# A change to a kernel

A Trainium2 kernel in Tile. Each change is traced through the code before it is run; then its result is given, and at the end why.

## The inputs

From the reference program:

~~~python
kernel_name = 'mk_adj_resnorm_d1_adj_512_9267eb'
def setup_inputs(seed: int = 0):
    np.random.seed(seed)
    _w = jnp.asarray
    def _rec_inputs():
        import jax
        import jax.numpy as jnp
        _gk = jax.random.key(seed)
        x = -0.0002928 + 1 * jax.random.normal(jax.random.fold_in(_gk, 1), (16, 1024, 512), jnp.float32)
        _w = (1.0 + jnp.arange(1024, dtype=jnp.float32)) ** -0.5
        _w = _w / _w.mean()
        _pij = jnp.clip(0.00390625 * _w[:, None] * _w[None, :], 0.0, 1.0)
        _a = jax.random.uniform(jax.random.fold_in(_gk, 2), (1024, 1024)) < _pij
        _af = _a.astype(jnp.float32)
        adj = _af
        return x, adj
    x, adj = _rec_inputs()
    def _L0_gnn_setup():
        import jax, jax.numpy as jnp
        import numpy as np
        B, N, D, H = (4, 2048, 512, 8)
        HD = D // H
        key = jax.random.key(seed)
        ks = jax.random.split(key, 10)
        x = jax.random.normal(ks[0], (B, N, D), dtype=jnp.float32)
        adj = (jax.random.uniform(ks[1], (N, N)) < 0.1).astype(jnp.float32)
        s = 1.0 / np.sqrt(D)
        Wq = jax.random.normal(ks[2], (D, D), dtype=jnp.float32) * s
        Wk = jax.random.normal(ks[3], (D, D), dtype=jnp.float32) * s
        Wv = jax.random.normal(ks[4], (D, D), dtype=jnp.float32) * s
        Wo = jax.random.normal(ks[5], (D, D), dtype=jnp.float32) * s
        bq = jnp.zeros((D,), jnp.float32)
        bk = jnp.zeros((D,), jnp.float32)
        bv = jnp.zeros((D,), jnp.float32)
        bo = jnp.zeros((D,), jnp.float32)
        return {'x': x, 'adj': adj, 'Wq': Wq, 'bq': bq, 'Wk': Wk, 'bk': bk, 'Wv': Wv, 'bv': bv, 'Wo': Wo, 'bo': bo}
    _L0_gnn_all = _L0_gnn_setup()
    _L0_gnn_in = {k: v for k, v in _L0_gnn_all.items() if k in ('Wq', 'bq', 'Wk', 'bk', 'Wv', 'bv', 'Wo', 'bo', )}
    del _L0_gnn_all
    return {
        "x": x,
        "adj": adj,
        "L0_gnn_Wq": _L0_gnn_in["Wq"],
        "L0_gnn_bq": _L0_gnn_in["bq"],
        "L0_gnn_Wk": _L0_gnn_in["Wk"],
        "L0_gnn_bk": _L0_gnn_in["bk"],
        "L0_gnn_Wv": _L0_gnn_in["Wv"],
        "L0_gnn_bv": _L0_gnn_in["bv"],
        "L0_gnn_Wo": _L0_gnn_in["Wo"],
        "L0_gnn_bo": _L0_gnn_in["bo"],
    }
~~~

## The kernel

This version passes the check below. Parts that the changes do not touch are left out, as marked.

~~~python
from contextlib import ExitStack
import concourse.bass as bass
import concourse.tile as tile
from concourse import mybir
from concourse.bass import ds, ts
from concourse.masks import make_identity
from concourse._compat import with_exitstack
F32 = mybir.dt.float32
BF16 = mybir.dt.bfloat16
I32 = mybir.dt.int32
AF = mybir.ActivationFunctionType
OP = mybir.AluOpType
AX = mybir.AxisListType
HEADS = 8
EPS = 1e-5
NEG = 1e9
LIMIT = 28.0
OWN = (7, 3, 3, 1, 1, 2, 2, 2)
BLOCKS = (5, 2, 1, 2, 2, 1, 1, 1)
DEGREE = (80, 16, 16, 16, 16, 16, 16, 16)
AHEAD = 8
KG_BUFS, QG_BUFS, QT_BUFS, PV_BUFS = 9, 5, 3, 6
NO_ROW = 65536.0
LAZY = 7
ROWS = 3
EARLY = 14
LEAD_IN = 34
EDGES_FROM = (-32, -16, -12, -8, -4, 0, 5, 10)
PRODUCT = 0.86
SUM = 0.87
TRANSPOSE = 0.44
LEAD_SHARE = 3.45
P = 128
def tile_general(tc, ident, W, bias_qk, bo_bc, x, adj, out):
    nc = tc.nc
    B, N, D = x.shape
    HD = D // HEADS
    NPAIR = D // P
    NT = N // P
    HALF = N // 2
    scale = 1.0 / HD ** 0.5
    with tc.tile_pool(name="gwork", bufs=1) as work, tc.tile_pool(name="gsmall", bufs=2) as small, \
            tc.tile_pool(name="gpsum", bufs=1, space=bass.MemoryType.PSUM) as psum:
        neg_half = work.tile([P, 1], F32, name="g_neg_half")
        nc.gpsimd.memset(neg_half, -0.5)
        with tc.For_i(0, B, 1) as b:
            xs = work.tile([P, NT, D], F32, name="g_x")
            nc.sync.dma_start(xs, x[ds(b, 1), :, :].rearrange("o (t p) d -> p (o t) d", p=P))
            xT = work.tile([P, NPAIR, N], F32, name="g_xT")
            for c in range(NPAIR):
                p = psum.tile([P, 2, HALF], F32, tag="g_big", name=f"g_pxT_{c}", bufs=3)
# ... lines 52 to 54 left out
            v = work.tile([P, NT, D], F32, name="g_v")
            for t in range(NT):
                p = psum.tile([P, 2, HALF], F32, tag="g_big", name=f"g_pv_{t}", bufs=3)
# ... lines 58 to 60 left out
            oT = work.tile([P, NPAIR, N], F32, name="g_oT")
            for hp in range(NPAIR):
                qk = []
                for i, name in enumerate("qk"):
                    p = psum.tile([P, 2, HALF], F32, tag="g_big", name=f"g_p{name}_{hp}", bufs=3)
# ... lines 66 to 71 left out
                    s = work.tile([P, N], F32, tag=f"g_{name}T", name=f"g_{name}T_{hp}")
# ... lines 73 to 79 left out
                for qt in range(NT):
                    m = work.tile([P, N], F32, tag="g_m", name=f"g_m_{hp}_{qt}", bufs=2)
                    nc.sync.dma_start(m, adj[ds(qt * P, P), :])
                    nc.gpsimd.tensor_scalar(m, m, -1.0, NEG, op0=OP.add, op1=OP.mult)
                    av = psum.tile([P, P], F32, tag="g_av", name=f"g_av_{hp}_{qt}")
                    for h in range(2):
                        sc = psum.tile([P, 2, HALF], F32, tag="g_big", name=f"g_sc_{hp}_{qt}_{h}", bufs=3)
# ... lines 87 to 90 left out
                        e = work.tile([P, N], F32, tag="g_e", name=f"g_e_{hp}_{qt}_{h}", bufs=2)
                        st = small.tile([P, 3], F32, name="g_st")
# ... lines 93 to 99 left out
                        pt = psum.tile([P, 2, HALF], F32, tag="g_big", name=f"g_pt_{hp}_{qt}_{h}", bufs=3)
                        for t in range(NT):
                            nc.tensor.transpose(pt[:, t // 4, ts(t % 4, P)], e[:, ts(t, P)], ident)
                        eT = work.tile([P, NT, P], F32, tag="g_eT", name=f"g_eT_{hp}_{qt}_{h}", bufs=2)
# ... lines 104 to 110 left out
            for t in range(NT):
                p = psum.tile([P, 2, HALF], F32, tag="g_big", name=f"g_po_{t}", bufs=3)
# ... lines 113 to 117 left out
                stats = small.tile([P, nc.vector.BN_STATS_DIM], F32, name="g_stats")
                mv = small.tile([P, nc.vector.BN_AGGR_DIM], F32, name="g_mv")
                nc.vector.bn_stats(stats, y)
                nc.vector.bn_aggr(mv, stats)
                rstd = small.tile([P, 1], F32, name="g_rstd")
# ... lines 123 to 141 left out
):
    nc = tc.nc
    B, N, D = x.shape
    HD = D // HEADS
    NPAIR = D // P
    NT = N // P
    HALF = N // 2
    HD2 = D // 2
    scale = 1.0 / HD ** 0.5
    assert N == 1024 and D == 512 and HD == 64 and max(BLOCKS) <= NT
    NS = sum(BLOCKS)
    NB = NS + sum(OWN)
    first = [sum(BLOCKS[:t]) for t in range(NT)]
    own = [sum(OWN[:t]) for t in range(NT)]
    const = ctx.enter_context(tc.tile_pool(name="const", bufs=1))
    ident = const.tile([P, P], F32, name="ident")
    make_identity(nc, ident)
    W = {}
    for name in "qkvo":
        W[name] = const.tile([P, NPAIR, D], F32, name=f"w{name}")
    weights = dict(q=wq, k=wk, v=wv, o=wo)
    bias_qk = const.tile([P, 2 * NPAIR], F32, name="bias_qk")
    bo_bc = const.tile([P, D], F32, name="bo_bc")
    flag = const.tile([1, 1], I32, name="flag")
    def broadcast(t, v):
        nc.scalar.dma_start(t, bass.AP(tensor=v.tensor, offset=v.offset, ap=[[0, P], [1, D]]))
    def load_w(name):
        nc.scalar.dma_start(W[name], weights[name].rearrange("(c p) e -> p c e", p=P))
    with ExitStack() as main:
        one = main.enter_context(tc.tile_pool(name="one", bufs=1))
        work = main.enter_context(tc.tile_pool(name="work", bufs=1))
        small = main.enter_context(tc.tile_pool(name="small", bufs=4))
        psum = main.enter_context(tc.tile_pool(name="psum", bufs=1, space=bass.MemoryType.PSUM))
        dram = main.enter_context(tc.tile_pool(name="dram", bufs=1, space=bass.MemoryType.DRAM))
        def fill_psum(name):
            return psum.tile([P, HALF], F32, tag="fill", name=name, bufs=6)
        neg_half = one.tile([P, 1], F32, name="neg_half")
        nc.gpsimd.memset(neg_half, -0.5)
        neg_one = one.tile([P, 1], F32, name="neg_one")
        nc.gpsimd.memset(neg_one, -1.0)
        mean = one.tile([P, 1], F32, name="mean")
        nc.gpsimd.memset(mean, 1.0 / N)
        place = one.tile([P, N], F32, name="place")
        nc.gpsimd.iota(place, pattern=[[1, N]], base=1, channel_multiplier=0, allow_small_or_imprecise_dtypes=True)
        placed = one.tile([P, max(BLOCKS)], F32, name="placed")
        nc.gpsimd.iota(placed, pattern=[[P, max(BLOCKS)]], base=1, channel_multiplier=1, allow_small_or_imprecise_dtypes=True)
        query = one.tile([P, NT], F32, name="query")
        nc.gpsimd.iota(query, pattern=[[P, NT]], base=0, channel_multiplier=1, allow_small_or_imprecise_dtypes=True)
        before = one.tile([P, P], F32, name="before")
        bq_bc = one.tile([P, D], F32, name="bq_bc")
        bk_norm = one.tile([P, 1], F32, name="bk_norm")
        sums = one.tile([P, NS, P], F32, name="sums")
        key_row = one.tile([P, NB], I32, name="key_row")
        query_row = one.tile([P, NS], I32, name="query_row")
        absent = one.tile([P, NB - NS], F32, name="absent")
        check = one.tile([P, 2 * NT], F32, name="check")
        gmax = one.tile([P, 2 * B], F32, name="gmax")
        kv_rows = [dram.tile([N + 1, 2 * D], F32, name=f"kv_rows_{i}") for i in range(ROWS)]
        q_rows = [dram.tile([N, D], F32, name=f"q_rows_{i}") for i in range(ROWS)]
        zero = work.tile([1, D], F32, tag="mean", name="zero", bufs=1)
        nc.gpsimd.memset(zero, 0.0)
        bias_rows = one.tile([2 * NPAIR, P], F32, name="bias_rows")
        bv_rows = one.tile([NPAIR, P], F32, name="bv_rows")
        def loads():
            load_w("q")
            broadcast(bq_bc, bq)
            nc.vector.tensor_scalar(bq_bc, bq_bc, scale, None, op0=OP.mult)
            yield
            load_w("k")
            load_w("v")
            yield
            load_w("o")
            nc.vector.tensor_scalar(before, place[:, 0:P], -1.0, query[:, 0:1], op0=OP.add, op1=OP.is_gt)
            yield
            for i in range(ROWS):
                nc.scalar.dma_start(kv_rows[i][N:N + 1, 0:D], zero)
            broadcast(bo_bc, bo)
            yield
            nc.scalar.dma_start(bias_rows[0:NPAIR, :], bq.rearrange("(c p) -> c p", p=P))
            nc.scalar.dma_start(bias_rows[NPAIR:, :], bk.rearrange("(c p) -> c p", p=P))
            nc.scalar.dma_start(bv_rows, bv.rearrange("(c p) -> c p", p=P))
        def bias_setup():
            bk_bc = work.tile([P, D], F32, tag="y", name="bk_bc", bufs=5)
            broadcast(bk_bc, bk)
            yield
            n8 = small.tile([P, HEADS], F32, name="bk_norms")
            nc.vector.tensor_tensor(bk_bc, bk_bc, bk_bc, op=OP.mult)
            nc.vector.tensor_reduce(n8, bk_bc.rearrange("p (h d) -> p h d", d=HD), axis=AX.X, op=OP.add)
            nc.vector.tensor_reduce(bk_norm, n8, axis=AX.X, op=OP.max)
            yield
            pb = fill_psum("pb")
            nc.tensor.transpose(pb[:, 0:2 * NPAIR], bias_rows, ident[:2 * NPAIR, :2 * NPAIR])
            nc.tensor.transpose(pb[:, 2 * NPAIR:3 * NPAIR], bv_rows, ident[:NPAIR, :NPAIR])
            yield
            nc.vector.tensor_copy(bias_qk, pb[:, 0:2 * NPAIR])
            bv_col = one.tile([P, NPAIR], F32, name="bv_col")
            nc.vector.tensor_copy(bv_col, pb[:, 2 * NPAIR:3 * NPAIR])
            bvb = work.tile([P, NPAIR, P], F32, tag="y", name="bvb", bufs=5)
            nc.vector.tensor_copy(bvb, bv_col[:, :, None].to_broadcast([P, NPAIR, P]))
            yield
            pb = fill_psum("pb3")
            for c in range(NPAIR):
                nc.tensor.matmul(pb, bvb[:, c, :], W["o"][:, c, :], start=(c == 0), stop=(c == NPAIR - 1))
            yield
            nc.vector.tensor_tensor(bo_bc, pb, bo_bc, op=OP.add)
        now, plan, urgent = [0], {}, []
        def later(k, fn):
            plan.setdefault(now[0] + k, []).append(fn)
        def edges(t):
            nb, J, K = BLOCKS[t], DEGREE[t], OWN[t]
            a = work.tile([P, N], F32, tag="adj", name=f"a_{t}", bufs=2)
            nc.sync.dma_start(a, adj[ds(t * P, P), :])
            v = work.tile([P, N], F32, tag="adj", name=f"codes_{t}", bufs=2)
            nc.gpsimd.tensor_tensor(v, a, place[:, 0:N], op=OP.mult)
            st = small.tile([P, 4], F32, name="est")
            deg, end, lim, off = (st[:, i:i + 1] for i in range(4))
            kl = small.tile([P, J + 2], F32, tag=f"kl{J}", name=f"kl_{t}", bufs=2)
            kr = small.tile([P, max(OWN)], F32, tag="kr", name=f"kr_{t}", bufs=2)
            yield
            nc.scalar.activation(a, a, AF.Copy, accum_out=deg)
            nc.scalar.activation(a, a, AF.Square, bias=neg_one, scale=2.0)
# ... lines 263 to 293 left out
            of = work.tile([P, max(BLOCKS) * P], F32, tag="of", name=f"of_{t}", bufs=1)
            o, span = of[:, 0:nb * P], place[:, 0:nb * P]
            nc.vector.tensor_scalar(o, span, off, None, op0=OP.is_gt)
            nc.vector.scalar_tensor_tensor(o, span, end, o, op0=OP.is_le, op1=OP.mult)
            yield
            step = min(nb, HALF // (J + 2))
            for i0 in range(0, nb, step):
                n = min(step, nb - i0)
                g0 = first[t] + i0
                pg = fill_psum(f"pe_{t}_{i0}")
                g = pg[:, 0:n * (J + 2)].rearrange("p (n j) -> p n j", n=n)
                for i in range(n):
                    nc.tensor.matmul(g[:, i, :], of[:, ts(i0 + i, P)], kl, start=True, stop=True)
                yield
                e = small.tile([P, 2, n], F32, tag=f"ee{n}", name=f"ee_{t}_{i0}", bufs=2)
                m = work.tile([P, n, J], F32, tag="em", name=f"em_{t}_{i0}", bufs=1)
                nc.vector.tensor_tensor(e[:, 0, :], placed[:, i0:i0 + n], g[:, :, J], op=OP.subtract)
                nc.vector.tensor_tensor(
                    m, place[:, None, 0:J].to_broadcast([P, n, J]), e[:, 0, :, None].to_broadcast([P, n, J]),
                    op=OP.is_equal,
                )
# ... lines 315 to 320 left out
            for i0 in range(0, nb, 4):
                n = min(4, nb - i0)
                pt = fill_psum(f"pof_{t}_{i0}")
                for i in range(n):
                    nc.tensor.transpose(pt[:, ts(i, P)], of[:, ts(i0 + i, P)], ident)
                yield
                nc.scalar.copy(
                    sums[:, first[t] + i0:first[t] + i0 + n, :], pt[:, 0:n * P].rearrange("p (n q) -> p n q", n=n)
                )
        X, XT, KV, VSUM, NRM, Y, OT, PS = {}, {}, {}, {}, {}, {}, {}, {}
        set_up = {}
        def load_x(b, t):
            if b < B:
                X[b, t] = work.tile([P, D], F32, tag="x", name=f"x_{b}_{t}", bufs=3)
                nc.sync.dma_start(X[b, t], x[b, ds(t * P, P), :])
        def transpose_x(b, t):
            def pe():
                xs = X.pop((b, t))
                p = fill_psum(f"pxT_{b}_{t}")
                for c in range(NPAIR):
                    nc.tensor.transpose(p[:, ts(c, P)], xs[:, ts(c, P)], ident)
                def out():
                    XT[b, t] = work.tile([P, D], F32, tag="xT", name=f"xT_{b}_{t}", bufs=4)
                    nc.scalar.copy(XT[b, t], p)
                    n = b * NT + t + 3
                    load_x(n // NT, n % NT)
                later(1, out)
            return [(TRANSPOSE, pe)]
        def product(name, lhs, w, out):
            def unit(c):
                if c == 0:
                    PS[name] = fill_psum(name)
                p = PS[name]
                nc.tensor.matmul(p, lhs()[:, ts(c, P)], w[:, c, :], start=(c == 0), stop=(c == NPAIR - 1))
                if c == NPAIR - 1:
                    del PS[name]
                    later(1, lambda: out(p))
            return [(PRODUCT, lambda c=c: unit(c)) for c in range(NPAIR)]
        def norm(b, t, i, s):
            if t == 0 and i == 0:
                NRM[b] = work.tile([P, 2, NT, HEADS], F32, tag="nrm", name=f"nrm_{b}", bufs=2)
            for h in range(HEADS):
                sq = work.tile([P, HD], F32, tag="sq", name=f"sq_{b}_{t}_{i}_{h}", bufs=2)
                nc.scalar.activation(sq, s[:, ts(h, HD)], AF.Square, accum_out=NRM[b][:, i, t, h:h + 1])
        def front(b, t):
            def out_q(p):
                assert gathered[0] >= NB * (b - ROWS + 1)
                q = work.tile([P, D], F32, tag="q", name=f"q_{b}_{t}", bufs=2)
                nc.vector.scalar_tensor_tensor(q, p, scale, bq_bc, op0=OP.mult, op1=OP.add)
                nc.sync.dma_start(q_rows[b % ROWS][ds(t * P, P), :], q)
                later(1, lambda: norm(b, t, 0, q))
            def out_k(p):
                kv = work.tile([P, 2 * D], F32, tag="kv", name=f"kv_{b}_{t}", bufs=3)
                KV[b, t] = kv
                nc.scalar.copy(kv[:, 0:D], p)
                later(1, lambda: norm(b, t, 1, kv[:, 0:D]))
            def out_v(p):
                kv = KV[b, t]
                XT.pop((b, t))
                nc.scalar.copy(kv[:, D:], p)
                nc.sync.dma_start(kv_rows[b % ROWS][ds(t * P, P), :], kv)
                later(1, add_v)
                if t == NT - 1:
                    later(2, mean_v)
            def add_v():
                if t == 1:
                    VSUM[b] = work.tile([P, D], F32, tag="vsum", name=f"vsum_{b}", bufs=1)
                    nc.vector.tensor_tensor(VSUM[b], KV.pop((b, 0))[:, D:], KV.pop((b, 1))[:, D:], op=OP.add)
                elif t > 1:
                    nc.vector.tensor_tensor(VSUM[b], VSUM[b], KV.pop((b, t))[:, D:], op=OP.add)
            def mean_v():
                urgent.append(mean_pe)
            def mean_pe():
                p = fill_psum(f"pm_{b}")
                nc.tensor.matmul(p[0:1, :], mean, VSUM.pop(b), start=True, stop=True)
                def out():
                    m = work.tile([1, D], F32, tag="mean", name=f"mean_{b}", bufs=1)
                    nc.scalar.copy(m, p[0:1, :])
                    nc.sync.dma_start(kv_rows[b % ROWS][N:N + 1, D:], m)
                    set_up[b] = True
                    nrm = NRM.pop(b)
                    for i in range(2):
                        nc.vector.tensor_reduce(
                            gmax[:, i * B + b:i * B + b + 1], nrm[:, i, :, :], axis=AX.XY, op=OP.max
                        )
                later(1, out)
            def lhs():
                return XT[b, t]
            units = []
            units += product(f"pq_{b}_{t}", lhs, W["q"], out_q)
            units += product(f"pk_{b}_{t}", lhs, W["k"], out_k)
            units += product(f"pv_{b}_{t}", lhs, W["v"], out_v)
            n = b * NT + t + 2
            if n < B * NT:
                units += transpose_x(n // NT, n % NT)
            return units
        loaded = {}
        def load_y(b, t):
            Y[b, t] = work.tile([P, D], F32, tag="y", name=f"y_{b}_{t}", bufs=5)
            loaded[b, t] = now[0]
            nc.sync.dma_start(Y[b, t], x[b, ds(t * P, P), :])
            later(2, lambda: nc.gpsimd.tensor_tensor(Y[b, t], Y[b, t], bo_bc, op=OP.add))
        def finish(b, t):
            def out(p):
                OT.pop((b, t))
                y = Y[b, t]
                st = small.tile([P, 5], F32, name="stats", bufs=6)
                nc.vector.scalar_tensor_tensor(y, p, 1.0, y, op0=OP.mult, op1=OP.add, accum_out=st[:, 0:1])
                def centre():
                    nc.vector.tensor_scalar(st[:, 1:2], st[:, 0:1], -1.0 / D, None, op0=OP.mult)
                def spread():
                    sq = work.tile([P, D], F32, tag="ysq", name=f"ysq_{b}_{t}", bufs=1)
                    nc.scalar.activation(sq, y, AF.Square, bias=st[:, 1:2], accum_out=st[:, 2:3])
                def root():
                    nc.gpsimd.tensor_scalar(st[:, 2:3], st[:, 2:3], 1.0 / D, EPS, op0=OP.mult, op1=OP.add)
                    nc.gpsimd.tensor_tensor(st[:, 3:4], st[:, 2:3], neg_half, op=OP.pow)
                    nc.gpsimd.tensor_tensor(st[:, 4:5], st[:, 3:4], st[:, 1:2], op=OP.mult)
                def norm_out():
                    nc.scalar.activation(y, y, AF.Identity, bias=st[:, 4:5], scale=st[:, 3:4])
                    nc.sync.dma_start(out_ap[b, ds(t * P, P), :], y)
                    del Y[b, t]
                later(1, centre)
                later(1, spread)
                later(2, root)
                later(4, norm_out)
            out_ap = out_dram
            return product(f"po_{b}_{t}", lambda: OT[b, t], W["o"], out)
        KG, QG, PV, PSUM, QT = {}, {}, {}, {}, {}
        blocks = [(b, t, i) for b in range(B) for t in range(NT) for i in range(OWN[t] + BLOCKS[t])]
        def gather(n):
            b, t, i = blocks[n]
            if i == 0:
                QT[b, t] = work.tile([P, D], F32, tag="qt", name=f"qt_{b}_{t}", bufs=QT_BUFS)
                nc.sync.dma_start(QT[b, t], q_rows[b % ROWS][ds(t * P, P), :])
            if i < OWN[t]:
                g = NS + own[t] + i
            else:
                g = first[t] + i - OWN[t]
                QG[n] = work.tile([P, D], F32, tag="qg", name=f"qg_{n}", bufs=QG_BUFS)
                nc.gpsimd.indirect_dma_start(
                    out=QG[n], out_offset=None, in_=q_rows[b % ROWS],
                    in_offset=bass.IndirectOffsetOnAxis(ap=query_row[:, g:g + 1], axis=0),
                )
            KG[n] = work.tile([P, 2 * D], F32, tag="kvg", name=f"kvg_{n}", bufs=KG_BUFS)
            nc.gpsimd.indirect_dma_start(
                out=KG[n], out_offset=None, in_=kv_rows[b % ROWS],
                in_offset=bass.IndirectOffsetOnAxis(ap=key_row[:, g:g + 1], axis=0),
                bounds_check=N, oob_is_err=False,
            )
        S = {}
        QK = {}
        def products(n):
            b, t, i = blocks[n]
            if i < OWN[t]:
                q = QT[b, t] if i < OWN[t] - 1 else QT.pop((b, t))
            else:
                q = QG.pop(n)
            QK[n] = work.tile([P, D], F32, tag="qk", name=f"qk_{n}", bufs=2)
            nc.vector.tensor_tensor(QK[n], q, KG[n][:, 0:D], op=OP.mult)
        def scores(n):
            S[n] = small.tile([P, HEADS], F32, tag="s", name=f"s_{n}", bufs=4)
            nc.vector.tensor_reduce(S[n], QK.pop(n).rearrange("p (h d) -> p h d", d=HD), axis=AX.X, op=OP.add)
        def exponentials(n):
            b, t, i = blocks[n]
            if i == 0:
                PV[n] = work.tile([P, D + HEADS], F32, tag="pv0", name=f"pv_{n}", bufs=2)
            else:
                PV[n] = work.tile([P, D + HEADS], F32, tag="pv", name=f"pv_{n}", bufs=PV_BUFS)
            bias = absent[:, own[t] + i:own[t] + i + 1] if i < OWN[t] else 0.0
            nc.scalar.activation(PV[n][:, D:], S.pop(n), AF.Exp, bias=bias)
        def by_act(n):
            b, t, i = blocks[n]
            return 0 < i < OWN[t] or (b == B - 1 and n % 2 == 0)
        def weigh(n):
            v, pv = KG.pop(n), PV[n]
            if by_act(n):
                for h in range(HEADS):
                    nc.scalar.activation(
                        pv[:, ts(h, HD)], v[:, ds(D + h * HD, HD)], AF.Copy, scale=pv[:, D + h:D + h + 1]
                    )
                return
            nc.vector.tensor_tensor(
                pv[:, 0:D].rearrange("p (h d) -> p h d", d=HD),
                v[:, D:].rearrange("p (h d) -> p h d", d=HD),
                pv[:, D:, None].to_broadcast([P, HEADS, HD]), op=OP.mult,
            )
        def add_own(n):
            b, t, i = blocks[n]
            pv = PV.pop(n)
            if i == 0:
                PV[b, t] = pv
            else:
                nc.vector.tensor_tensor(PV[b, t], PV[b, t], pv, op=OP.add)
        def add_up(n):
            b, t, i = blocks[n]
            i -= OWN[t]
            if i == 0:
                PSUM[b, t] = psum.tile([P, 2, HALF], F32, tag="sum", name=f"sum_{b}_{t}", bufs=1)
            m, pv = sums[:, first[t] + i, :], PV.pop(n)
            kw = dict(start=(i == 0), stop=(i == BLOCKS[t] - 1))
            nc.tensor.matmul(PSUM[b, t][:, 0, 0:HD2], m, pv[:, 0:HD2], **kw)
            nc.tensor.matmul(PSUM[b, t][:, 1, 0:HD2 + HEADS], m, pv[:, HD2:], **kw)
        def normalise(b, t):
            s, pv = PSUM.pop((b, t)), PV.pop((b, t))
            o = work.tile([P, D], F32, tag="o", name=f"o_{b}_{t}", bufs=2)
            r = small.tile([P, HEADS], F32, tag="rden", name=f"rden_{b}_{t}", bufs=2)
# ... lines 527 to 534 left out
            def transpose():
                p = fill_psum(f"poT_{b}_{t}")
                for c in range(NPAIR):
                    nc.tensor.transpose(p[:, ts(c, P)], o[:, ts(c, P)], ident)
                def out():
                    OT[b, t] = work.tile([P, D], F32, tag="oT", name=f"oT_{b}_{t}", bufs=LAZY + 2)
                    nc.scalar.copy(OT[b, t], p)
                    later(1, lambda: done.append((b, t)))
                later(1, out)
            later(1, lambda: urgent.append(transpose))
        def guard():
            g = small.tile([P, 4], F32, name="g")
# ... lines 547 to 554 left out
            m = small.tile([4, 1], F32, name="gm")
# ... lines 556 to 560 left out
            r = small.tile([1, 8], F32, name="r")
# ... lines 562 to 576 left out
        done, gathered = [], [0]
        for i in range(KG_BUFS):
            nc.gpsimd.memset(work.tile([P, 2 * D], F32, tag="kvg", name=f"kvg_first_{i}", bufs=KG_BUFS), 0.0)
        total = len(blocks)
        prep = {}
        for t in range(NT):
            prep.setdefault(EDGES_FROM[t], []).append(edges(t))
        prep.setdefault(8 - LEAD_IN, []).append(bias_setup())
        preps = [loads()]
        prep.setdefault((B - 1) * NB, []).append(guard())
        with tc.manual_schedule():
            fronts = transpose_x(0, 0) + transpose_x(0, 1)
            for b in range(B):
                for t in range(NT):
                    fronts += front(b, t)
            fronts_time = sum(u[0] for u in fronts)
            batch_time = fronts_time / B
            finishing, last_finish = [], -LEAD_IN
# ... lines 595 to 598 left out
            while n < total or plan or urgent or done or finishing:
                now[0] = n
                if n < 0:
                    share = LEAD_SHARE if n > -LEAD_IN else TRANSPOSE * 1.5
                elif n % NB == 0:
                    left = sum(u[0] for u in fronts)
                    goal = fronts_time - (n // NB + 2 + EARLY / NB) * batch_time
                    share = (max(0.0, left - goal) + NT * NPAIR * PRODUCT + NS * SUM) / NB
                while gathered[0] < min(n + AHEAD + 1, total) and blocks[gathered[0]][0] in set_up:
                    gather(gathered[0])
                    gathered[0] += 1
                if 0 <= n + 3 < total:
                    exponentials(n + 3)
                if 0 <= n + 4 < total:
                    products(n + 4)
                if 0 <= n + 1 < total and not by_act(n + 1):
                    weigh(n + 1)
                if 0 <= n < total and blocks[n][2] < OWN[blocks[n][1]]:
                    add_own(n)
                if 0 <= n + 4 < total:
                    scores(n + 4)
                if 1 <= n <= total and (n == total or blocks[n][2] == 0):
                    normalise(*blocks[n - 1][:2])
                for fn in plan.pop(n, ()):
# ... lines 623 to 633 left out
                while credit > 0 or urgent:
# ... lines 635 to 640 left out
                    units = finishing or fronts
                    if not units:
                        if urgent:
                            urgent.pop(0)()
                            continue
                        break
                    cost, fn = units.pop(0)
                    fn()
                    credit -= cost
                    first_unit = False
                credit = min(credit, share)
                preps += prep.pop(n, [])
                preps = [g for g in preps if next(g, True) is None]
                n += 1
    word = nc.values_load(
        flag[0:1, 0:1], min_val=0, max_val=1, skip_runtime_bounds_check_because="the guard writes 0 or 1"
    )
    with tc.If(word > 0):
        tile_general(tc, ident, W, bias_qk, bo_bc, x, adj, out)
_INS = ['x', 'adj', 'L0_gnn_Wq', 'L0_gnn_bq', 'L0_gnn_Wk', 'L0_gnn_bk', 'L0_gnn_Wv', 'L0_gnn_bv', 'L0_gnn_Wo', 'L0_gnn_bo']
_OUTS = [((16, 1024, 512), 'float32')]
def kernel(**inputs):
    import numpy as _np
    import concourse.bacc as _bacc
    import concourse.tile as _tile
    from concourse import mybir as _mybir
    from concourse.bass_utils import run_bass_kernel_spmd as _run
    nc = _bacc.Bacc("TRN2", target_bir_lowering=False, num_devices=1)
    arrays, args = {}, []
    for name in _INS:
        a = _np.ascontiguousarray(inputs[name])
        arrays[f"in_{name}_dram"] = a
        args.append(nc.dram_tensor(f"in_{name}_dram", a.shape, _mybir.dt.from_np(a.dtype), kind="ExternalInput").ap())
    for i, (shape, dtype) in enumerate(_OUTS):
        dt = _mybir.dt.from_np(_np.dtype(dtype))
        args.append(nc.dram_tensor(f"out_{i}_dram", shape, dt, kind="ExternalOutput").ap())
    with _tile.TileContext(nc) as tc:
        kernel_body(tc, *args)
    r = _run(nc, [arrays], core_ids=[0])
    got = tuple(r.results[0][f"out_{i}_dram"] for i in range(len(_OUTS)))
    return got[0]
~~~

## The check

Each version is built for the chip and then run in the instruction-level simulator with its race detector on. The run must end, and the outputs must be finite and agree with the reference within bounds. A version can fail by a data race, a semaphore race, a deadlock, NaN or inf, wrong values, a read of memory that it has not written, or a refusal by the build. The simulator fills memory that was never written with NaN and refuses most reads of bytes that still belong to an earlier tile. Tile gives a tile its slot at its first write; tiles of one tag take their slots in the order in which the code first writes them, while other ready work may be reordered; a deadlock over slots is found when the kernel is built.

## Change 1, to the kernel above

~~~diff
--- before.py
+++ after.py
@@ -19,9 +19,9 @@
 BLOCKS = (5, 2, 1, 2, 2, 1, 1, 1)
 DEGREE = (80, 16, 16, 16, 16, 16, 16, 16)
 AHEAD = 8
-KG_BUFS, QG_BUFS, QT_BUFS, PV_BUFS = 9, 5, 3, 6
+KG_BUFS, QG_BUFS, QT_BUFS, PV_BUFS = 8, 4, 3, 5
 NO_ROW = 65536.0
-LAZY = 7
+LAZY = 2
 ROWS = 3
 EARLY = 14
 LEAD_IN = 34
@@ -31,7 +31,7 @@
 TRANSPOSE = 0.44
 LEAD_SHARE = 3.45
 P = 128
-def tile_general(tc, ident, W, bias_qk, bo_bc, x, adj, out):
+def tile_general(tc, ident, W, wk, wv, bias_qk, bo_bc, x, adj, out):
     nc = tc.nc
     B, N, D = x.shape
     HD = D // HEADS
@@ -41,6 +41,10 @@
     scale = 1.0 / HD ** 0.5
     with tc.tile_pool(name="gwork", bufs=1) as work, tc.tile_pool(name="gsmall", bufs=2) as small, \
             tc.tile_pool(name="gpsum", bufs=1, space=bass.MemoryType.PSUM) as psum:
+        W = dict(W)
+        for name, w in (("k", wk), ("v", wv)):
+            W[name] = work.tile([P, NPAIR, D], F32, name=f"g_w{name}")
+            nc.sync.dma_start(W[name], w.rearrange("(c p) e -> p c e", p=P))
         neg_half = work.tile([P, 1], F32, name="g_neg_half")
         nc.gpsimd.memset(neg_half, -0.5)
         with tc.For_i(0, B, 1) as b:
@@ -157,16 +161,15 @@
     ident = const.tile([P, P], F32, name="ident")
     make_identity(nc, ident)
     W = {}
-    for name in "qkvo":
+    for name in "qo":
         W[name] = const.tile([P, NPAIR, D], F32, name=f"w{name}")
-    weights = dict(q=wq, k=wk, v=wv, o=wo)
     bias_qk = const.tile([P, 2 * NPAIR], F32, name="bias_qk")
     bo_bc = const.tile([P, D], F32, name="bo_bc")
     flag = const.tile([1, 1], I32, name="flag")
     def broadcast(t, v):
         nc.scalar.dma_start(t, bass.AP(tensor=v.tensor, offset=v.offset, ap=[[0, P], [1, D]]))
-    def load_w(name):
-        nc.scalar.dma_start(W[name], weights[name].rearrange("(c p) e -> p c e", p=P))
+    def load_w(t, w):
+        nc.scalar.dma_start(t, w.rearrange("(c p) e -> p c e", p=P))
     with ExitStack() as main:
         one = main.enter_context(tc.tile_pool(name="one", bufs=1))
         work = main.enter_context(tc.tile_pool(name="work", bufs=1))
@@ -174,7 +177,7 @@
         psum = main.enter_context(tc.tile_pool(name="psum", bufs=1, space=bass.MemoryType.PSUM))
         dram = main.enter_context(tc.tile_pool(name="dram", bufs=1, space=bass.MemoryType.DRAM))
         def fill_psum(name):
-            return psum.tile([P, HALF], F32, tag="fill", name=name, bufs=6)
+            return psum.tile([P, HALF], F32, tag="fill", name=name, bufs=4)
         neg_half = one.tile([P, 1], F32, name="neg_half")
         nc.gpsimd.memset(neg_half, -0.5)
         neg_one = one.tile([P, 1], F32, name="neg_one")
@@ -190,6 +193,10 @@
         before = one.tile([P, P], F32, name="before")
         bq_bc = one.tile([P, D], F32, name="bq_bc")
         bk_norm = one.tile([P, 1], F32, name="bk_norm")
+        B11, B21, B22, T1, T2, T3, T4 = (
+            one.tile([P, 2, D], F32, name=name) for name in ("b11", "b21", "b22", "t1", "t2", "t3", "t4")
+        )
+        B12 = [None]
         sums = one.tile([P, NS, P], F32, name="sums")
         key_row = one.tile([P, NB], I32, name="key_row")
         query_row = one.tile([P, NS], I32, name="query_row")
@@ -198,19 +205,29 @@
         gmax = one.tile([P, 2 * B], F32, name="gmax")
         kv_rows = [dram.tile([N + 1, 2 * D], F32, name=f"kv_rows_{i}") for i in range(ROWS)]
         q_rows = [dram.tile([N, D], F32, name=f"q_rows_{i}") for i in range(ROWS)]
-        zero = work.tile([1, D], F32, tag="mean", name="zero", bufs=1)
+        zero = work.tile([1, D], F32, tag="q", name="zero", bufs=2)
         nc.gpsimd.memset(zero, 0.0)
         bias_rows = one.tile([2 * NPAIR, P], F32, name="bias_rows")
         bv_rows = one.tile([NPAIR, P], F32, name="bv_rows")
         def loads():
-            load_w("q")
+            load_w(W["q"], wq)
             broadcast(bq_bc, bq)
             nc.vector.tensor_scalar(bq_bc, bq_bc, scale, None, op0=OP.mult)
             yield
-            load_w("k")
-            load_w("v")
-            yield
-            load_w("o")
+            B12[0] = work.tile([P, 2, D], F32, tag="kv", name="b12", bufs=5)
+            load_w(B11, wk[0:HD2, :])
+            load_w(B21, wk[HD2:D, :])
+            load_w(B12[0], wv[0:HD2, :])
+            load_w(B22, wv[HD2:D, :])
+            yield
+            load_w(W["o"], wo)
+            yield
+            nc.vector.tensor_tensor(T1, B12[0], B11, op=OP.subtract)
+            yield
+            nc.vector.tensor_tensor(T2, B22, T1, op=OP.subtract)
+            nc.vector.tensor_tensor(T3, B22, B12[0], op=OP.subtract)
+            nc.vector.tensor_tensor(T4, B21, T2, op=OP.subtract)
+            yield
             nc.vector.tensor_scalar(before, place[:, 0:P], -1.0, query[:, 0:1], op0=OP.add, op1=OP.is_gt)
             yield
             for i in range(ROWS):
@@ -221,7 +238,7 @@
             nc.scalar.dma_start(bias_rows[NPAIR:, :], bk.rearrange("(c p) -> c p", p=P))
             nc.scalar.dma_start(bv_rows, bv.rearrange("(c p) -> c p", p=P))
         def bias_setup():
-            bk_bc = work.tile([P, D], F32, tag="y", name="bk_bc", bufs=5)
+            bk_bc = work.tile([P, D], F32, tag="y", name="bk_bc", bufs=4)
             broadcast(bk_bc, bk)
             yield
             n8 = small.tile([P, HEADS], F32, name="bk_norms")
@@ -236,7 +253,7 @@
             nc.vector.tensor_copy(bias_qk, pb[:, 0:2 * NPAIR])
             bv_col = one.tile([P, NPAIR], F32, name="bv_col")
             nc.vector.tensor_copy(bv_col, pb[:, 2 * NPAIR:3 * NPAIR])
-            bvb = work.tile([P, NPAIR, P], F32, tag="y", name="bvb", bufs=5)
+            bvb = work.tile([P, NPAIR, P], F32, tag="y", name="bvb", bufs=4)
             nc.vector.tensor_copy(bvb, bv_col[:, :, None].to_broadcast([P, NPAIR, P]))
             yield
             pb = fill_psum("pb3")
@@ -249,9 +266,9 @@
             plan.setdefault(now[0] + k, []).append(fn)
         def edges(t):
             nb, J, K = BLOCKS[t], DEGREE[t], OWN[t]
-            a = work.tile([P, N], F32, tag="adj", name=f"a_{t}", bufs=2)
+            a = work.tile([P, N], F32, tag="kv", name=f"a_{t}", bufs=5)
             nc.sync.dma_start(a, adj[ds(t * P, P), :])
-            v = work.tile([P, N], F32, tag="adj", name=f"codes_{t}", bufs=2)
+            v = work.tile([P, N], F32, tag="kv", name=f"codes_{t}", bufs=5)
             nc.gpsimd.tensor_tensor(v, a, place[:, 0:N], op=OP.mult)
             st = small.tile([P, 4], F32, name="est")
             deg, end, lim, off = (st[:, i:i + 1] for i in range(4))
@@ -297,6 +314,7 @@
             nc.vector.scalar_tensor_tensor(o, span, end, o, op0=OP.is_le, op1=OP.mult)
             yield
             step = min(nb, HALF // (J + 2))
+            assert step * J <= D
             for i0 in range(0, nb, step):
                 n = min(step, nb - i0)
                 g0 = first[t] + i0
@@ -306,7 +324,7 @@
                     nc.tensor.matmul(g[:, i, :], of[:, ts(i0 + i, P)], kl, start=True, stop=True)
                 yield
                 e = small.tile([P, 2, n], F32, tag=f"ee{n}", name=f"ee_{t}_{i0}", bufs=2)
-                m = work.tile([P, n, J], F32, tag="em", name=f"em_{t}_{i0}", bufs=1)
+                m = work.tile([P, D], F32, tag="w", name=f"em_{t}_{i0}", bufs=1)[:, 0:n * J].rearrange("p (n j) -> p n j", n=n)
                 nc.vector.tensor_tensor(e[:, 0, :], placed[:, i0:i0 + n], g[:, :, J], op=OP.subtract)
                 nc.vector.tensor_tensor(
                     m, place[:, None, 0:J].to_broadcast([P, n, J]), e[:, 0, :, None].to_broadcast([P, n, J]),
@@ -327,7 +345,7 @@
                 nc.scalar.copy(
                     sums[:, first[t] + i0:first[t] + i0 + n, :], pt[:, 0:n * P].rearrange("p (n q) -> p n q", n=n)
                 )
-        X, XT, KV, VSUM, NRM, Y, OT, PS = {}, {}, {}, {}, {}, {}, {}, {}
+        X, XT, SX, KV, VSUM, NRM, Y, OT, PS = {}, {}, {}, {}, {}, {}, {}, {}, {}
         set_up = {}
         def load_x(b, t):
             if b < B:
@@ -344,8 +362,18 @@
                     nc.scalar.copy(XT[b, t], p)
                     n = b * NT + t + 3
                     load_x(n // NT, n % NT)
+                    if t % 2 and (b, t) != (0, 1):
+                        later(1, combine)
+                def combine():
+                    s = [work.tile([P, HD2], F32, tag=f"s{i}", name=f"s{i}_{b}_{t}", bufs=1 + i // 4) for i in (1, 2, 3, 4)]
+                    x0, x1 = XT[b, t - 1], XT[b, t]
+                    nc.vector.tensor_tensor(s[0], x1[:, 0:HD2], x1[:, HD2:D], op=OP.add)
+                    nc.vector.tensor_tensor(s[2], x0[:, 0:HD2], x1[:, 0:HD2], op=OP.subtract)
+                    nc.vector.tensor_tensor(s[1], s[0], x0[:, 0:HD2], op=OP.subtract)
+                    nc.vector.tensor_tensor(s[3], x0[:, HD2:D], s[1], op=OP.subtract)
+                    SX[b, t // 2] = s
                 later(1, out)
-            return [(TRANSPOSE, pe)]
+            return [(TRANSPOSE, pe, None)]
         def product(name, lhs, w, out):
             def unit(c):
                 if c == 0:
@@ -355,46 +383,53 @@
                 if c == NPAIR - 1:
                     del PS[name]
                     later(1, lambda: out(p))
-            return [(PRODUCT, lambda c=c: unit(c)) for c in range(NPAIR)]
+            return [(PRODUCT, lambda c=c: unit(c), None) for c in range(NPAIR)]
         def norm(b, t, i, s):
             if t == 0 and i == 0:
                 NRM[b] = work.tile([P, 2, NT, HEADS], F32, tag="nrm", name=f"nrm_{b}", bufs=2)
             for h in range(HEADS):
                 sq = work.tile([P, HD], F32, tag="sq", name=f"sq_{b}_{t}_{i}_{h}", bufs=2)
                 nc.scalar.activation(sq, s[:, ts(h, HD)], AF.Square, accum_out=NRM[b][:, i, t, h:h + 1])
-        def front(b, t):
-            def out_q(p):
+        def pair(b, j):
+            tt = 2 * j, 2 * j + 1
+            R = {}
+            def new_kv(i):
+                KV[b, tt[i]] = work.tile([P, 2 * D], F32, tag="kv", name=f"kv_{b}_{tt[i]}", bufs=5)
+                return KV[b, tt[i]]
+            def out_q(i, p):
                 assert gathered[0] >= NB * (b - ROWS + 1)
-                q = work.tile([P, D], F32, tag="q", name=f"q_{b}_{t}", bufs=2)
+                q = work.tile([P, D], F32, tag="q", name=f"q_{b}_{tt[i]}", bufs=2)
                 nc.vector.scalar_tensor_tensor(q, p, scale, bq_bc, op0=OP.mult, op1=OP.add)
-                nc.sync.dma_start(q_rows[b % ROWS][ds(t * P, P), :], q)
-                later(1, lambda: norm(b, t, 0, q))
-            def out_k(p):
-                kv = work.tile([P, 2 * D], F32, tag="kv", name=f"kv_{b}_{t}", bufs=3)
-                KV[b, t] = kv
+                nc.sync.dma_start(q_rows[b % ROWS][ds(tt[i] * P, P), :], q)
+                later(1, lambda: norm(b, tt[i], 0, q))
+            def out_k(i, p):
+                kv = new_kv(i)
                 nc.scalar.copy(kv[:, 0:D], p)
-                later(1, lambda: norm(b, t, 1, kv[:, 0:D]))
-            def out_v(p):
-                kv = KV[b, t]
-                XT.pop((b, t))
-                nc.scalar.copy(kv[:, D:], p)
-                nc.sync.dma_start(kv_rows[b % ROWS][ds(t * P, P), :], kv)
-                later(1, add_v)
-                if t == NT - 1:
-                    later(2, mean_v)
+                later(1, lambda: norm(b, tt[i], 1, kv[:, 0:D]))
+            def out_v(i, p):
+                nc.scalar.copy(KV[b, tt[i]][:, D:], p)
+                send(i)
+            def send(i):
+                kv = KV[b, tt[i]]
+                nc.sync.dma_start(kv_rows[b % ROWS][ds(tt[i] * P, P), :], kv)
+                R["sent"] = R.get("sent", 0) + 1
+                if R["sent"] == 2:
+                    later(1, add_v)
+                    if j == NT // 2 - 1:
+                        later(2, lambda: urgent.append(mean_pe))
             def add_v():
-                if t == 1:
+                kv = [KV.pop((b, t))[:, D:] for t in tt]
+                if j == 0:
                     VSUM[b] = work.tile([P, D], F32, tag="vsum", name=f"vsum_{b}", bufs=1)
-                    nc.vector.tensor_tensor(VSUM[b], KV.pop((b, 0))[:, D:], KV.pop((b, 1))[:, D:], op=OP.add)
-                elif t > 1:
-                    nc.vector.tensor_tensor(VSUM[b], VSUM[b], KV.pop((b, t))[:, D:], op=OP.add)
-            def mean_v():
-                urgent.append(mean_pe)
+                    nc.vector.tensor_tensor(VSUM[b], kv[0], kv[1], op=OP.add)
+                else:
+                    for v in kv:
+                        nc.vector.tensor_tensor(VSUM[b], VSUM[b], v, op=OP.add)
             def mean_pe():
                 p = fill_psum(f"pm_{b}")
                 nc.tensor.matmul(p[0:1, :], mean, VSUM.pop(b), start=True, stop=True)
                 def out():
-                    m = work.tile([1, D], F32, tag="mean", name=f"mean_{b}", bufs=1)
+                    m = work.tile([1, D], F32, tag="q", name=f"mean_{b}", bufs=2)
                     nc.scalar.copy(m, p[0:1, :])
                     nc.sync.dma_start(kv_rows[b % ROWS][N:N + 1, D:], m)
                     set_up[b] = True
@@ -404,19 +439,82 @@
                             gmax[:, i * B + b:i * B + b + 1], nrm[:, i, :, :], axis=AX.XY, op=OP.max
                         )
                 later(1, out)
-            def lhs():
-                return XT[b, t]
+            def lhs(i):
+                return lambda: XT[b, tt[i]]
+            q0, q1 = (product(f"pq_{b}_{tt[i]}", lhs(i), W["q"], lambda p, i=i: out_q(i, p)) for i in range(2))
+            n = b * NT + 2 * j + 2
+            xt = [u for t in (n, n + 1) if t < B * NT for u in transpose_x(t // NT, t % NT)]
+            if (b, j) == (0, 0):
+                def plain(i, name, top, bottom, out):
+                    def unit(c):
+                        if c == 0:
+                            PS[name] = fill_psum(name)
+                        w = top() if c < 2 else bottom
+                        nc.tensor.matmul(PS[name], XT[b, tt[i]][:, ts(c, P)], w[:, c % 2, :], start=(c == 0), stop=(c == 3))
+                        if c == 3:
+                            p = PS.pop(name)
+                            later(1, lambda: out(i, p))
+                    return [(PRODUCT, lambda c=c: unit(c), None) for c in range(NPAIR)]
+                units = q0 + q1 + xt
+                for i in range(2):
+                    units += plain(i, f"pk_{i}", lambda: B11, B21, out_k)
+                for i in range(2):
+                    units += plain(i, f"pv_{i}", lambda: B12[0], B22, out_v)
+                return units
+            def a(i, h):
+                return XT[b, tt[i]][:, ts(h, HD2)]
+            def unit(bank, tag, left, right, first, after, *needs):
+                def pe():
+                    if first:
+                        R[bank] = psum.tile(
+                            [P, HALF], F32, tag=tag, name=f"p{bank}_{b}_{j}", bufs=4 if tag == "fill" else 2
+                        )
+                    l = left()
+                    for c in range(2):
+                        nc.tensor.matmul(
+                            R[bank], l[:, ts(c, P)], right[:, c, :], start=(first and c == 0), stop=(c == 1),
+                            skip_group_check=True,
+                        )
+                    if after:
+                        later(1, after)
+                return [(2 * PRODUCT, pe, lambda: all(k in R for k in needs) and (b, j) in SX)]
+            def temp(name):
+                R[name] = work.tile([P, D], F32, tag=name, name=f"{name}_{b}_{j}", bufs=1)
+                return R[name]
+            def out_e():
+                nc.scalar.copy(temp("e"), R["x"])
+            def out_w():
+                nc.vector.tensor_tensor(temp("w"), R["y"], R["e"], op=OP.add)
+            def out_g():
+                nc.vector.tensor_tensor(temp("g"), R["y"], R["e"], op=OP.add)
+            def out_k1():
+                kv = KV[b, tt[1]]
+                nc.vector.tensor_tensor(kv[:, 0:D], R["y"], R["e"], op=OP.add)
+                send(1)
+                later(1, lambda: norm(b, tt[1], 1, kv[:, 0:D]))
+            def out_v1():
+                nc.vector.tensor_tensor(new_kv(1)[:, D:], R["z"], R["g"], op=OP.add)
+                R["v1"] = True
+            def out_v0():
+                nc.vector.tensor_tensor(KV[b, tt[0]][:, D:], R["z"], R["w"], op=OP.add)
+                send(0)
+            def s(i):
+                return lambda: SX[b, j][i - 1]
             units = []
-            units += product(f"pq_{b}_{t}", lhs, W["q"], out_q)
-            units += product(f"pk_{b}_{t}", lhs, W["k"], out_k)
-            units += product(f"pv_{b}_{t}", lhs, W["v"], out_v)
-            n = b * NT + t + 2
-            if n < B * NT:
-                units += transpose_x(n // NT, n % NT)
+            units += unit("x", "fill", lambda: a(0, 0), B11, True, out_e)
+            units += unit("y", "yz", s(2), T2, True, out_w)
+            units += q0
+            units += unit("x", "fill", lambda: a(0, 1), B21, False, lambda: out_k(0, R["x"]), "e")
+            units += unit("y", "yz", s(3), T3, False, out_g, "w")
+            units += unit("z", "yz", s(1), T1, True, lambda: later(1, out_v1))
+            units += xt
+            units += q1
+            units += unit("y", "yz", lambda: a(1, 1), T4, False, out_k1, "g")
+            units += unit("z", "yz", s(4), B22, False, out_v0, "v1")
             return units
         loaded = {}
         def load_y(b, t):
-            Y[b, t] = work.tile([P, D], F32, tag="y", name=f"y_{b}_{t}", bufs=5)
+            Y[b, t] = work.tile([P, D], F32, tag="y", name=f"y_{b}_{t}", bufs=4)
             loaded[b, t] = now[0]
             nc.sync.dma_start(Y[b, t], x[b, ds(t * P, P), :])
             later(2, lambda: nc.gpsimd.tensor_tensor(Y[b, t], Y[b, t], bo_bc, op=OP.add))
@@ -490,7 +588,7 @@
             nc.scalar.activation(PV[n][:, D:], S.pop(n), AF.Exp, bias=bias)
         def by_act(n):
             b, t, i = blocks[n]
-            return 0 < i < OWN[t] or (b == B - 1 and n % 2 == 0)
+            return 0 < i < OWN[t] or ((b == B - 1 or i >= OWN[t]) and n % 2 == 0)
         def weigh(n):
             v, pv = KG.pop(n), PV[n]
             if by_act(n):
@@ -587,8 +685,8 @@
         with tc.manual_schedule():
             fronts = transpose_x(0, 0) + transpose_x(0, 1)
             for b in range(B):
-                for t in range(NT):
-                    fronts += front(b, t)
+                for j in range(NT // 2):
+                    fronts += pair(b, j)
             fronts_time = sum(u[0] for u in fronts)
             batch_time = fronts_time / B
             finishing, last_finish = [], -LEAD_IN
@@ -604,13 +702,13 @@
                     left = sum(u[0] for u in fronts)
                     goal = fronts_time - (n // NB + 2 + EARLY / NB) * batch_time
                     share = (max(0.0, left - goal) + NT * NPAIR * PRODUCT + NS * SUM) / NB
-                while gathered[0] < min(n + AHEAD + 1, total) and blocks[gathered[0]][0] in set_up:
-                    gather(gathered[0])
-                    gathered[0] += 1
                 if 0 <= n + 3 < total:
                     exponentials(n + 3)
                 if 0 <= n + 4 < total:
                     products(n + 4)
+                while gathered[0] < min(n + AHEAD + 1, total) and blocks[gathered[0]][0] in set_up:
+                    gather(gathered[0])
+                    gathered[0] += 1
                 if 0 <= n + 1 < total and not by_act(n + 1):
                     weigh(n + 1)
                 if 0 <= n < total and blocks[n][2] < OWN[blocks[n][1]]:
@@ -644,7 +742,13 @@
                             urgent.pop(0)()
                             continue
                         break
-                    cost, fn = units.pop(0)
+                    cost, fn, ready = units[0]
+                    if ready and not ready():
+                        if urgent:
+                            urgent.pop(0)()
+                            continue
+                        break
+                    del units[0]
                     fn()
                     credit -= cost
                     first_unit = False
@@ -656,7 +760,7 @@
         flag[0:1, 0:1], min_val=0, max_val=1, skip_runtime_bounds_check_because="the guard writes 0 or 1"
     )
     with tc.If(word > 0):
-        tile_general(tc, ident, W, bias_qk, bo_bc, x, adj, out)
+        tile_general(tc, ident, W, wk, wv, bias_qk, bo_bc, x, adj, out)
 _INS = ['x', 'adj', 'L0_gnn_Wq', 'L0_gnn_bq', 'L0_gnn_Wk', 'L0_gnn_bk', 'L0_gnn_Wv', 'L0_gnn_bv', 'L0_gnn_Wo', 'L0_gnn_bo']
 _OUTS = [((16, 1024, 512), 'float32')]
 def kernel(**inputs):
~~~

### Trace

1. Hunks in order.
- Constants: KG_BUFS 9→8, QG_BUFS 5→4, PV_BUFS 6→5, LAZY 7→2 (tag "oT" 9→4).
- `tile_general` takes wk and wv and loads its own k and v weights.
- W keeps q and o; `load_w(t, w)`.
- Tag "fill" 6→4.
- New B11, B21, B22 and T1..T4, each [P,2,512]; B12 in tag "kv"; zero and mean in tag "q".
- `loads` is longer by three yields; "y" 5→4.
- Edge tiles a and codes move from "adj" (2) to "kv" (5); "em" moves to tag "w" (1).
- `combine` makes s1..s4; `pair` replaces `front`, with banks x ("fill") and y, z ("yz", 2), and tags e, w, g (1 each).
- `by_act` is widened; `gather` moves below `products`; units carry a ready test.

2. Algebra. A11, A12 are the halves of x0; A21, A22 those of x1. S1=A21+A22, S2=S1-A11, S3=A11-A21, S4=A12-S2; T1=B12-B11, T2=B22-T1, T3=B22-B12, T4=B21-T2. Bank x: A11·B11, copied to e, then +A12·B21 = k0. Bank y: S2T2, w=y+e; +S3T3, g=y+e; +A22·T4, k1=y+e. Bank z: S1T1, v1=z+g; +S4B22, v0=z+w. Expanded, k1=A21B11+A22B21 and v0=A11B12+A12B22. The values are right.

3. PSUM. fill 4 + yz 2 + sum (two banks) = 8 banks. The first matmul of each bank starts the group; the later ones use start=False, and no other group enters that bank in between. Engine reads between matmuls are synchronised reads of a partial sum, which the Trainium skill's PSUM page allows. Next pair's y is issued 5.16 units after P4 starts, beyond one share of 3.45, so `out_k1` precedes it.

4. SBUF in KiB per partition. Freed: W 16, adj 8, em 1.6, mean 2, kvg 4, qg 2, pv about 2, oT 10, y 2, near 47.6. Added: seven tiles 28, kv 8, s-tags 5, e/w/g 6, in all 47. The sum does not grow. `tile_general` gains 16 against the 16 that const lost.

5. Gather. At step n, `products(n+4)` pops QG first, so n+5..n+8 are four tiles. KG holds n+1..n+8, eight. Moving the gather costs one step at the start: products(0) runs at n=-4, so gather(0) must run at -5. The last z unit of batch 0 starts 80.08 cost after T0 and T1, less the 0.22 overshoot: near n=-10. `out_v0` -9, mean_pe -7, set_up -6. Gather at -5 finds it.

6. Stalls from the ready test. Distances: P1→P2 6.88, P6→P7 6.88, P7→P4 7.76 minus its first parts, P5→last z 7.76 against two shares of 6.9; second transpose→next P1 7.32 against 6.9. No lasting stall.

7. s-tags. S1, S2 and S3 of a pair are read before its `xt` units; S4 is read after them and has 2 slots. XT has 4 slots for two pairs. Tag "q": zero lives to the late `loads` step (n=-28), q0's norm precedes out_q of q1 in plan(-31), so two slots suffice.

8. Tag "kv". B12, a, codes and two kv tiles make five at the start; later a, codes and at most three kv tiles. The former adj limit of 2 bounds the edge part, since the edge generators keep their times. A free slot exists each time.

9. Tag "w" with one slot. Does em ever meet a live w? w is written in `out_w`, and its last reader is `out_v0`: `R["z"], R["w"]`, at the end of the pair. Pair costs: pair (0,0) takes 21.52, the others 19.8. From n=-33 with 3.45 each, pair (0,1): P6 starts at 23.24, issued n=-27, w written -26; last z starts at 39.6, issued -22, v0 at -21. Pair (0,2): w -20 to -15. Pair (0,3): w -14 to -9. Pair (1,0): w -8 to -4. Pair (1,1): w from -3.

10. Preps run after the plan and units of each step, so em finds the slot free only in the preps of steps up to -27 and at -21, -15, -9, -4. After that gaps come about every six steps.

11. When is em written? `edges(t)` starts at -32, -16, -12, -8, ... and advances one yield per step; part of its body is left out. Yet t=1 and t=2 share DEGREE 16 and OWN 3, and nothing printed makes their yields before the first em differ. So their em writes fall at -16+d and -12+d, four apart. The gaps lie 6, 6 and 5 apart, and near six apart later. The two cannot both hit one, whatever d is, unless both precede -27, which their starts exclude.

12. Consequence. The em write, a VectorE `tensor_tensor` into m, needs the single slot. It is held by w until `out_v0`, a VectorE add later in the code, which is not issued until a later step. Under `tc.manual_schedule()` with the code's order kept, VectorE, a strict FIFO, stands at em while the read that frees the slot is behind it. Correction to step 8: counting slots closes "kv", but "w" has no spare.

13. Could reordering rescue it? `out_v0` depends on banks z and w, not on em, so a scheduler free to hoist it would get through. The printed lines do not settle that; the manual schedule speaks against it.

14. Left-out lines: the rest of edges, the add_up calls, the by_act weigh. PV with five slots cannot be fully counted.

15. Forecast: algebra, banks and space hold. The first fault expected is a slot cycle on tag "w", found at build. The remaining doubt is how much the scheduler may reorder.

Verdict before the run: it deadlocks (chance of passing: 30 in 100).

### Result

The version deadlocked.

~~~text
DeadlockException: Deadlock detected!
Tile em_0_0_619 (needed by I-621, InstTensorTensor from kernel.py::329) is waiting for a slot of tag 'w' of pool 'work' (bufs=1); all of that tag's slots are held by w_0_2_523.
If the tiles on a line above must be live at the same time, raise bufs= for their tag or give some of them another tag.
  line 781, in kernel: with _tile.TileContext(nc) as tc:
~~~

## Trying a fix

Steps 9 and 12 found it: `em_0_0` waits at line 329, the write into `m`, for the only "w" slot; `w_0_2`, of pair (0,2), holds it until `out_v0`. The block is `edges(0)`, not step 11's later tiles. Tag "qk" has room: `scores` ends each tile before the preps.

~~~diff
--- before.py
+++ after.py
@@ -325,5 +325,5 @@
                 yield
                 e = small.tile([P, 2, n], F32, tag=f"ee{n}", name=f"ee_{t}_{i0}", bufs=2)
-                m = work.tile([P, D], F32, tag="w", name=f"em_{t}_{i0}", bufs=1)[:, 0:n * J].rearrange("p (n j) -> p n j", n=n)
+                m = work.tile([P, D], F32, tag="qk", name=f"em_{t}_{i0}", bufs=2)[:, 0:n * J].rearrange("p (n j) -> p n j", n=n)
                 nc.vector.tensor_tensor(e[:, 0, :], placed[:, i0:i0 + n], g[:, :, J], op=OP.subtract)
                 nc.vector.tensor_tensor(
~~~

`products(n + 4)` and `scores(n + 4)` run in one step, so at most one "qk" tile is live and none when the preps run. `em` needed one slot before the change, so two suffice. The shape is that of `QK`, so space does not grow, and "w" is left to the pairs. What remains is a fault hidden behind this one: "fill" with four slots, where two transposes, a product and the edge tiles meet. Chance of passing: 77 in 100.

The patched version passed the check.

The pass confirms that one "w" slot was the fault, and that "fill" with four slots holds in the check; the patched version was not run on a chip. The patch cures the fault for the check and keeps the change. While a mask is live the products have one "qk" slot, which is enough by the count above; how long a mask lives is in left-out lines. A tag of its own, as before the change, would take up to 1.6 KiB per partition, about 1 KiB more than the 0.6 that the sums of step 4 leave; whether that fits is not shown.

## Why change 1 failed

A tile keeps its slot until its last access, here a read. Under `tc.manual_schedule()` a first write that needs the slot may not stand in front of that access in the code when both are on the same engine. The rule comes from the message and from the stated slot order. Before the change the mask had its own tag "em", so only an earlier mask could hold its slot.

On a chip. The build stops while the instructions are being ordered, so no program exists and nothing reaches a chip.

The trace in hindsight. Steps 9, 10 and 12 decided it, and the recounted windows hold. Step 11 argued through t=1 and t=2, while the tile that met the conflict was of t=0. False: step 5, "80.08 cost after T0 and T1": it is 79.2 after them and 80.08 with them; n = -10 stands. False: step 10, "After that gaps come about every six steps", and step 11, "near six apart later": from n = 0 four pairs share 36 steps, about nine apart on average, so "whatever d is" is unproved for late writes. Step 9's "the others 19.8" is false for the very last pair, which has no transposes and takes 18.92; no window changes. The result settles the reordering doubt of step 13. Step 14 rests on left-out lines; the `edges` timing in steps 8 and 11 does so in part. The patched version's pass agrees with steps 2 to 4: the values, banks and space held.

To carry over. When a tile is moved to a tag of another pipeline under a manual schedule, check at each first write on that tag, by either pipeline, that fewer of its earlier tiles than `bufs` still have an access to come in the code. With one slot, the holder's last access must come before the newcomer's first write when both are on the same engine. Do this for every trip, with the step numbers at which both run.
